# A change to a kernel

A Trainium2 kernel in raw Bass. Each change is traced through the code before it is run; then its result is given, and at the end why.

## The inputs

From the reference program:

~~~python
kernel_name = 'mk_vit_tower_d1_tok_img1024_r4_126472'
~~~

The reference program's inputs, by name, type and shape:

~~~text
x: float32 [16, 4, 128, 256]
L0_tok_w1: float32 [32, 128]
L0_tok_b1: float32 [32]
L0_tok_w2: float32 [512, 32]
L0_tok_b2: float32 [512]
L0_attn_Wq: float32 [256, 256]
L0_attn_Wk: float32 [256, 256]
L0_attn_Wv: float32 [256, 256]
L0_attn_Wo: float32 [256, 256]
L0_attn_rel_emb: float32 [32, 16]
L0_ffn_Wg: float32 [256, 8]
L0_ffn_bg: float32 [8]
L0_ffn_W1: float32 [8, 256, 1024]
L0_ffn_b1: float32 [8, 1024]
L0_ffn_W2: float32 [8, 1024, 256]
L0_ffn_b2: float32 [8, 256]
~~~

## The kernel

This version passes the check below. Parts that the changes do not touch are left out, as marked.

~~~python
from contextlib import ExitStack
import numpy as np
import concourse.bass as bass
from concourse import mybir
F32 = mybir.dt.float32
I32 = mybir.dt.int32
ALU = mybir.AluOpType
ACT = mybir.ActivationFunctionType
AX = mybir.AxisListType
P = 128
B, G, S, D = 16, 4, 128, 256
DC = D // P
HEADS, HD = 16, 16
HPC = P // HD
CH = 4
NCH = HEADS // CH
TOKH = 32
E, H, TOPK = 8, 1024, 2
HC = H // P
BUCKETS, MAX_DIST = 32, 128
LN_EPS = 1e-5
GATE_EPS = 1e-12
NG = 4
N_TOK = B * S
SLOTS = N_TOK * TOPK
TILES = SLOTS // P + E - 1
REGION = N_TOK + P
LROWS = (E * REGION + P) // P
FOLD = 16
META = 4
HIGHEST = 3.0e38
def relative_buckets():
    r = np.arange(-(S - 1), S)
    half, exact = BUCKETS // 2, BUCKETS // 4
    far = np.maximum(np.abs(r), 1).astype(np.float32) / np.float32(exact)
    far = np.log(far) / np.float32(np.log(MAX_DIST / exact)) * np.float32(half - exact)
    far = np.minimum(exact + far.astype(np.int32), half - 1)
    bucket = np.where(r > 0, half, 0) + np.where(np.abs(r) < exact, np.abs(r), far)
    return (np.arange(BUCKETS)[:, None] == bucket[None, :]).astype(np.float32)
def vit_layer_kernel(nc, x, tok_w1, tok_b1, tok_w2, tok_b2, Wq, Wk, Wv, Wo, rel_emb,
                     Wg, bg, W1, b1, W2, b2, out):
    rel_hot = nc.inline_tensor(relative_buckets(), "rel_hot").ap()
    NREL = 2 * S - 1
    rel_dram = nc.dram_tensor("rel_dram", [HEADS, NREL + 1], F32)
    xn_dram = nc.dram_tensor("xn_dram", [N_TOK, D], F32)
    meta_dram = nc.dram_tensor("meta_dram", [E * REGION + P, META], F32)
    y_dram = nc.dram_tensor("y_dram", [SLOTS + P, D], F32)
    with ExitStack() as ctx:
        def sb(name, shape, dt=F32):
            return ctx.enter_context(nc.sbuf_tensor(name, shape, dt))
        def ps(name):
            return ctx.enter_context(nc.psum_tensor(name, [P, 512], F32))
        def sem(name):
            return ctx.enter_context(nc.semaphore(name))
        w1s = sb("w1s", [P, E * DC * H])
        xw2 = sb("xw2", [P, B * G * D])
        x_v = xw2[:, :].rearrange("p (b g d) -> p b g d", b=B, g=G)
        h_all = sb("h_all", [P, B * D])
        relb = sb("relb", [P, HEADS * S])
        kbd = sb("kbd", [P, DC * HPC * S])
        v_s = sb("v_s", [P, D])
        ctx_n = sb("ctx_n", [P, D])
        prob = [sb(f"prob{i}", [P, HEADS * S]) for i in range(2)]
        pT = [sb(f"pT{i}", [P, CH * S]) for i in range(2)]
        wT = [sb(f"wT{i}", [P, DC * D]) for i in range(4)]
# ... lines 66 to 72 left out
        before = sb("before", [P, P])
# ... lines 74 to 93 left out
        seen = sb("seen", [P, E])
        pos = sb("pos", [P, NG * TOPK], I32)
        meta = sb("meta", [P, NG * TOPK * META])
        e_minus = sb("e_minus", [P, E])
        e_base = sb("e_base", [P, E])
        tokid = sb("tokid", [P, B])
        b1T = sb("b1T", [P, E * HC])
        c_n = sb("c_n", [1, E])
# ... lines 102 to 115 left out
        rel_mirror = kbd
        mirror = xn1[:, 0:P]
        sel = w1s[:, (E - 1) * DC * H:E * DC * H]
        w2T_tok = sel[0:TOKH, 0:G * P]
        w1T_tok = sel[:, 512:512 + TOKH]
        tl, te = sel[:, 576:576 + G * B], sel[:, 640:640 + G * B]
        xsum, tmx, tsm, trc = (sel[:, 704 + i * B:704 + (i + 1) * B] for i in range(4))
        tokh = sel[0:TOKH, 768:768 + B]
        padrecs = sel[:, 800:800 + LROWS * META]
        fold = w1s[:, (E - 2) * DC * H:(E - 1) * DC * H]
        folded = sel[:, 1540:1540 + B * FOLD]
        pad_slot = sel[:, 1400:1400 + LROWS].bitcast(I32)
        hpre = prob[0][:, 0:H]
        hT = prob[0][:, H:2 * H]
        xs = prob[1][:, 0:D]
        xsT = prob[1][:, D:2 * D]
        ysum = prob[1][:, 2 * D:3 * D]
        yout = prob[1][:, 3 * D:4 * D]
        ypair = w1s[:, 0:B * TOPK * D]
        metas = kbd[:, 0:TILES * META]
        c_ge, c_gt, c_w = (kbd[0:1, 256 + i * TILES * E:][:, 0:n] for i, n in enumerate(
            (TILES * E, TILES * E, E * E)))
        c_e, c_pass, c_in, c_ok, c_row = (kbd[0:1, 1280 + i * TILES:1280 + (i + 1) * TILES] for i in range(5))
        tile_no = kbd[0:1, 1536:1536 + TILES]
        incl = kbd[0:1, 1600:1600 + E * E]
        psS = [ps("psS0"), ps("psS1")]
        psP = [ps("psP0"), ps("psP1")]
        psQK = ps("psQK")
        psVO = ps("psVO")
        psCX = ps("psCX")
        psG = ps("psG")
        LGC, RKC = DC * S, DC * S + E
        x_in = [sem(f"x_in{i}") for i in range(B // NG)]
        small_in, relemb_in = sem("small_in"), sem("relemb_in")
        relrow_out = sem("relrow_out")
        rel_in = sem("rel_in")
        w1_in = sem("w1_in")
# ... lines 153 to 158 left out
        dv_const = sem("dv_const")
        setup_ps = sem("setup_ps")
        setup_sb = sem("setup_sb")
        rel_ps = sem("rel_ps")
        rel_sb = sem("rel_sb")
        xsum_ok, xpart, xpart_ok = sem("xsum_ok"), sem("xpart"), sem("xpart_ok")
        tokh_ps, tokh_sb = sem("tokh_ps"), sem("tokh_sb")
        tl_ps, tl_step, te_sb = sem("tl_ps"), sem("tl_step"), sem("te_sb")
        tok_first = sem("tok_first")
        tok_acc = sem("tok_acc")
        ln1, ln1_pow = sem("ln1"), sem("ln1_pow")
        cxT_ps, cxT_sb = sem("cxT_ps"), sem("cxT_sb")
        qk_ps, v_ps = sem("qk_ps"), sem("v_ps")
        qk_sb, v_sb = sem("qk_sb"), sem("v_sb")
        k_sb = [sem("k_sb0"), sem("k_sb1")]
        s_ps, s_min, s_exp, s_rcp = (sem(n) for n in ("s_ps", "s_min", "s_exp", "s_rcp"))
        pT_ps, pT_sb, pv_ps = sem("pT_ps"), sem("pT_sb"), sem("pv_ps")
        ctx_ok, o_ps, h2_sb = sem("ctx_ok"), sem("o_ps"), sem("h2_sb")
        ln2, ln2_pow, xn2_out = sem("ln2"), sem("ln2_pow"), sem("xn2_out")
        x2T_ps, x2T_sb, lg_ps, lg_sb = sem("x2T_ps"), sem("x2T_sb"), sem("lg_ps"), sem("lg_sb")
        gate_step, gate_exp, gate_exp_in = sem("gate_step"), sem("gate_exp"), sem("gate_exp_in")
        recs_out = sem("recs_out")
        rank_ps, pos_ok, scat = sem("rank_ps"), sem("pos_ok"), sem("scat")
        cnt_ps, cnt_step, tables_ok = sem("cnt_ps"), sem("cnt_step"), sem("tables_ok")
        pad_ok, pad_out, metas_in = sem("pad_ok"), sem("pad_out"), sem("metas_in")
        tok_now_ok, x_gath = sem("tok_now_ok"), sem("x_gath")
        xsT_ps, xsT_sb = sem("xsT_ps"), sem("xsT_sb")
        hid_ps, hid_sb = sem("hid_ps"), sem("hid_sb")
        hT_ps, hT_sb = sem("hT_ps"), sem("hT_sb")
        y_ps, y_step, y_sb, y_scat = sem("y_ps"), sem("y_step"), sem("y_sb"), sem("y_scat")
        pair_in = [sem(f"pair_in{i}") for i in range(B // NG)]
        add_step, fin_ok, fin_out = sem("add_step"), sem("fin_ok"), sem("fin_out")
        LN1_N = 4
        LN2_N = 4
        GATE_N = 28
        PICKS_AT = 25
        def hcol(b, n=1):
            return h_all[:, bass.ds(b * D, n * D)]
        def chunks(t, n, w):
            return t.rearrange("p (n w) -> p n w", n=n, w=w)
        def over(t, n):
            return t.unsqueeze(2).to_broadcast([t.shape[0], t.shape[1], n])
        def under(t, n):
            return t.unsqueeze(1).to_broadcast([t.shape[0], n, t.shape[1]])
        def later(b, n=0):
            return not isinstance(b, int) or b > n
        def mask_keys(eng, b, c):
            eng.wait_ge(qk_sb, b + 1)
            if later(b):
                eng.wait_ge(s_ps, NCH * b)
            eng.tensor_tensor(
                chunks(kbd[:, c * HPC * S:(c + 1) * HPC * S], HPC, S),
                under(qkT[:, (DC + c) * S:(DC + c + 1) * S], HPC), over(hmask[:, :], S), ALU.mult) \
                .then_inc(k_sb[c], 1)
        def own_wait(eng):
            eng.sem_inc(waited[eng.engine], 1)
        def part(t, a, b):
            return t.rearrange("p (g b) -> p g b", g=G)[:, :, a:b]
        block = ctx.enter_context(nc.Block())
        @block.sync
        def _(sp):
            for t, w in enumerate((Wq, Wk, Wv, Wo)):
                sp.dma_start(chunks(w_raw[t], DC, D), w.rearrange("(c p) i -> p c i", p=P)) \
                    .then_inc(small_in, 16)
            for b in range(B):
                if b == NG:
                    sp.wait_ge(relrow_out, 16)
                sp.dma_start(x_v[:, b], x[b].rearrange("g c d -> c g d")).then_inc(x_in[b // NG], 16)
            w1_v = w1s[:, :].rearrange("p (e c h) -> p e c h", e=E, c=DC)
            for e in range(E):
                if e == E - 2:
                    sp.wait_ge(xpart_ok, B // NG - 1)
                if e == E - 1:
                    sp.wait_ge(tl_step, 12)
                    sp.wait_ge(pad_out, 16)
                sp.dma_start(w1_v[:, e], W1[e].rearrange("(c p) h -> p c h", p=P)).then_inc(w1_in, 16)
            w2_e = xw2[:, :].rearrange("p (e c d) -> p e c d", e=E, c=HC)
            def store_xn2(b):
                sp.wait_ge(ln2, LN2_N * (b + 1))
                sp.dma_start(xn_dram.ap()[bass.ds(b * S, S), :], xn2[:, :]).then_inc(xn2_out, 16)
            with sp.Fori(0, E) as e:
                sp.wait_ge(tok_acc, (G - 1) * (2 * e + 2))
                sp.dma_start(w2_e[:, bass.ds(e, 1)], W2[bass.ds(e, 1)].rearrange(
                    "e (c p) d -> p e c d", p=P)).then_inc(w2_in, 16)
                for u in range(2):
                    store_xn2(2 * e + u)
            sp.wait_ge(s_min, NCH * B)
            sp.dma_start(relb[:, 0:E * D], b2.rearrange("e d -> (e d)").partition_broadcast(P)) \
                .then_inc(b2_in, 16)
            sp.wait_ge(tables_ok, 1)
            sp.wait_ge(scat, 16 * TOPK * B)
            def load_records(j):
                row = sp.value_load(tile_row[0:1, bass.ds(j, 1)], min_val=0, max_val=E * REGION)
                sp.dma_start(metas[:, bass.ds(j * META, META)],
                             meta_dram.ap()[bass.ds(row, P), :]).then_inc(metas_in, 16)
            load_records(0)
            with sp.Fori(1, TILES) as j:
                sp.wait_ge(metas_in, 16 * j)
                load_records(j)
            sp.wait_ge(y_scat, 16 * TILES)
            sp.wait_ge(hid_ps, TILES)
            y_pairs = y_dram.ap()[0:SLOTS, :].rearrange("(b p k) d -> p b (k d)", p=P, k=TOPK)
            y_v = ypair.rearrange("p (b n) -> p b n", b=B)
            for i in range(B // NG):
                sp.dma_start(y_v[:, NG * i:NG * i + NG], y_pairs[:, NG * i:NG * i + NG]) \
                    .then_inc(pair_in[i], 16)
            out_v = out.rearrange("b p d -> p b d")
            h_v = h_all[:, :].rearrange("p (b d) -> p b d", b=B)
            for i in range(B // NG):
                sp.wait_ge(fin_ok, i + 1)
                sp.dma_start(out_v[:, NG * i:NG * i + NG], h_v[:, NG * i:NG * i + NG]) \
                    .then_inc(fin_out, 16)
            sp.wait_ge(fin_out, 16 * (B // NG))
        @block.gpsimd
        def _(pool):
            pool.sem_inc(recs_out, 1)
            pool.memset(ident[:, :], 0.0).then_inc(gp_const, 1)
            pool.memset(mirror, 0.0).then_inc(gp_const, 1)
            pool.memset(before[:, :], 1.0).then_inc(gp_const, 1)
            pool.memset(hmask[:, :], -float(HD) ** -0.5).then_inc(gp_const, 1)
            pool.memset(padrecs[:, :], 0.0).then_inc(gp_const, 1)
            pool.wait_ge(gp_const, 5)
            pool.affine_select(out=ident[:, :], in_=ident[:, :], compare_op=ALU.not_equal, fill=1.0,
                               base=0, pattern=[[-1, P]], channel_multiplier=1).then_inc(gp_const, 1)
            pool.affine_select(out=mirror, in_=mirror, compare_op=ALU.not_equal, fill=1.0,
                               base=-(P - 1), pattern=[[1, P]], channel_multiplier=1).then_inc(gp_const, 1)
            pool.affine_select(out=before[:, :], in_=before[:, :], compare_op=ALU.is_gt, fill=0.0,
                               base=0, pattern=[[1, P]], channel_multiplier=-1).then_inc(gp_const, 1)
            pool.affine_select(out=hmask[:, :], in_=hmask[:, :], compare_op=ALU.is_ge, fill=0.0,
                               base=0, pattern=[[-HD, HPC]], channel_multiplier=1).then_inc(gp_const, 1)
            pool.iota(pad_slot, pattern=[[1, LROWS]], base=0, channel_multiplier=LROWS) \
                .then_inc(gp_const, 1)
            pool.iota(e_minus[:, :], pattern=[[1, E]], base=-E, channel_multiplier=0,
                      allow_small_or_imprecise_dtypes=True).then_inc(gp_const, 1)
            pool.iota(e_base[:, :], pattern=[[REGION, E]], base=0, channel_multiplier=0,
                      allow_small_or_imprecise_dtypes=True).then_inc(gp_const, 1)
            pool.iota(tokid[:, :], pattern=[[S, B]], base=0, channel_multiplier=1,
                      allow_small_or_imprecise_dtypes=True).then_inc(gp_const, 1)
            pool.wait_ge(gp_const, 9)
# ... lines 298 to 300 left out
            pool.wait_ge(pad_ok, 2)
            pool.dma_start(meta_dram.ap().rearrange("(p n) w -> p (n w)", p=P), padrecs) \
                .then_inc(pad_out, 16)
            def rstd_of(i, ln, n, done):
                pool.wait_ge(ln, n)
                pool.wait_ge(dv_const, 1)
                pool.tensor_tensor(rstd[i][:, :], ve[i][:, :], minus_half[:, :], ALU.pow) \
                    .then_inc(done, 1)
            def scatter_records(g, a, b):
                pool.wait_ge(pos_ok, g + 2)
                pool.wait_ge(pad_out, 16)
                own_wait(pool)
                for i in range(a, b):
                    pool.indirect_dma_start(
                        out=meta_dram.ap()[:, :],
                        out_offset=bass.IndirectOffsetOnAxis(ap=pos[:, i:i + 1], axis=0),
                        in_=meta[:, i * META:(i + 1) * META], in_offset=None).then_inc(scat, 16)
            def records_out(g):
                pool.wait_ge(scat, 16 * NG * TOPK * (g + 1))
                pool.sem_inc(recs_out, 1)
            def step(i, front=True, late=True, nxt=True, batch=None, half=0):
                if nxt:
                    rstd_of(0, ln1, LN1_N * (i + 1) + 3, ln1_pow)
                if front:
                    mask_keys(pool, i, 1)
                if late:
                    rstd_of(1, ln2, LN2_N * (i - 2) + 3, ln2_pow)
                if batch is not None:
                    scatter_records(batch, half * NG, (half + 1) * NG)
                    if half == TOPK - 1:
                        records_out(batch)
            def group(g, last=False):
                step(g * NG + 6)
                step(g * NG + 7, nxt=not last)
                step(g * NG + 8, front=not last, nxt=not last, batch=g, half=0)
                step(g * NG + 9, front=not last, nxt=not last, batch=g, half=1)
            fold_steps = [0]
            def fold_images(n):
                pool.wait_ge(x_in[n], 16 * NG)
                if n > 1:
                    pool.wait_ge(xpart_ok, n - 1)
                src, w = chunks(xw2[:, n * NG * G * D:(n + 1) * NG * G * D], NG, G * D), G * D // 2
                part_sums = chunks(fold, NG, w)
                while w >= FOLD:
                    dst = part_sums[:, :, 0:w] if w > FOLD else chunks(folded, B, FOLD)[:, n * NG:(n + 1) * NG]
                    i = pool.tensor_tensor(dst, src[:, :, 0:w], src[:, :, w:2 * w], ALU.add)
                    if w > FOLD:
                        i.then_inc(xpart, 1)
# ... lines 349 to 364 left out
            pool.iota(tile_no, pattern=[[1, TILES]], base=0, channel_multiplier=0,
                      allow_small_or_imprecise_dtypes=True).then_inc(gp_late, 1)
            pool.memset(incl, 1.0).then_inc(gp_late, 1)
            pool.wait_ge(gp_late, 2)
            pool.affine_select(out=incl, in_=incl, compare_op=ALU.is_ge, fill=0.0, base=0,
                               pattern=[[1, E], [-1, E]], channel_multiplier=0).then_inc(gp_late, 1)
            scatter_records(B // NG - 1, 0, NG * TOPK)
            def gather(j):
                pool.wait_ge(tok_now_ok, j + 1)
                own_wait(pool)
                pool.indirect_dma_start(
                    out=xs, out_offset=None, in_=xn_dram.ap()[:, :],
                    in_offset=bass.IndirectOffsetOnAxis(ap=tok_now[:, 0:1], axis=0)) \
                    .then_inc(x_gath, 16)
            def scatter(j):
                pool.wait_ge(y_sb, j + 2)
                own_wait(pool)
                pool.indirect_dma_start(
                    out=y_dram.ap()[:, :],
                    out_offset=bass.IndirectOffsetOnAxis(ap=dst_now[:, 0:1], axis=0),
                    in_=yout, in_offset=None).then_inc(y_scat, 16)
            pool.wait_ge(xn2_out, 16 * B)
            gather(0)
            pool.wait_ge(xsT_ps, 1)
            gather(1)
            pool.wait_ge(xsT_ps, 2)
            gather(2)
            with pool.Fori(1, TILES - 2) as j:
                pool.wait_ge(xsT_ps, j + 2)
                gather(j + 2)
                scatter(j - 1)
            scatter(TILES - 3)
            scatter(TILES - 2)
            scatter(TILES - 1)
        @block.scalar
        def _(act):
            act.dma_start(rel_hot_s, rel_hot).then_inc(relemb_in, 16)
            act.dma_start(rel_emb_s, rel_emb).then_inc(relemb_in, 16)
            act.dma_start(tok_w1_raw, tok_w1).then_inc(small_in, 16)
            act.dma_start(chunks(tok_w2_raw, G, TOKH), tok_w2.rearrange("(c g) h -> c g h", g=G)) \
                .then_inc(small_in, 16)
            act.dma_start(tb1[:, :], tok_b1.unsqueeze(1)).then_inc(small_in, 16)
            act.dma_start(tb2[:, :], tok_b2.rearrange("(c g) -> c g", g=G)).then_inc(small_in, 16)
            act.dma_start(b1_raw, b1.rearrange("e (c p) -> (e c) p", p=P)).then_inc(small_in, 16)
            act.dma_start(chunks(wg_s[:, :], DC, E), Wg.rearrange("(c p) e -> p c e", p=P)) \
                .then_inc(small_in, 16)
            act.dma_start(bg_s[:, :], bg.partition_broadcast(P)).then_inc(small_in, 16)
            act.wait_ge(rel_ps, 1)
            act.copy(rel_rows, psG[0:HEADS, 0:NREL]).then_inc(rel_sb, 1)
            act.wait_ge(rel_sb, 1)
            act.dma_start(rel_dram.ap()[:, 0:NREL], rel_rows).then_inc(relrow_out, 16)
            act.wait_ge(relrow_out, 16)
            act.dma_start(chunks(rel_mirror[:, :], HEADS, S),
                          bass.AP(rel_dram, 0, [(1, P), (NREL + 1, HEADS), (1, S)])) \
                .then_inc(rel_in, 16)
            def select_hidden(n, a, b):
                act.wait_ge(tokh_ps, n + 1)
                act.activation(tokh[:, a:b], psG[0:TOKH, 256 + a:256 + b], ACT.Gelu_apprx_tanh,
                               bias=tb1[:, 0:1], scale=1.0 / D).then_inc(tokh_sb, 1)
            def select_exps(n, a, b):
                act.wait_ge(tl_step, 6 * n + 3)
                act.activation(part(te, a, b), part(tl, a, b), ACT.Exp).then_inc(te_sb, 1)
            def first_group(b):
                act.wait_ge(tl_step, 6 if isinstance(b, int) and b < NG else 12)
                act.activation(hcol(b), xw2[:, bass.ds(b * (G * D), D)], ACT.Copy,
                               scale=tsel[:, bass.ds(b, 1)]).then_inc(tok_first, 1)
            def cxT_evac(b):
                act.wait_ge(cxT_ps, b + 1)
                if later(b):
                    act.wait_ge(v_ps, min(b, B) if isinstance(b, int) else b)
                if isinstance(b, int) and b > B:
                    act.wait_ge(o_ps, b - 2)
                lo = 0 if later(b, 1) else DC * S
                hi = DC * S if isinstance(b, int) and b >= B else 2 * DC * S
                act.copy(cxT[:, lo:hi], psCX[:, lo:hi]).then_inc(cxT_sb, 1)
            def qk_evac(b):
                act.wait_ge(qk_ps, b + 1)
                if later(b):
                    act.wait_ge(s_ps, NCH * b)
                act.copy(qkT[:, :], psQK[:, :]).then_inc(qk_sb, 1)
            def pT_evac(b, c):
                act.wait_ge(pT_ps, NCH * b + c + 1)
                if isinstance(b, int) and b == 0 and c < 2:
                    pass
                else:
                    act.wait_ge(pv_ps, NCH * b + c - 1)
                act.copy(pT[c % 2][:, :], psP[c % 2][:, :]).then_inc(pT_sb, 1)
# ... lines 452 to 463 left out
            def v_evac(b):
                act.wait_ge(v_ps, b + 1)
                if later(b):
                    act.wait_ge(pv_ps, NCH * b)
                if later(b, 1):
                    act.wait_ge(h2_sb, b - 1)
                act.copy(v_s[:, :], psVO[:, 0:D]).then_inc(v_sb, 1)
            def x2T_evac(b):
                act.wait_ge(x2T_ps, b + 1)
                if not (isinstance(b, int) and b == 0):
                    act.wait_ge(lg_ps, b)
                act.copy(x2T[:, :], psG[:, 0:DC * S]).then_inc(x2T_sb, 1)
            def step(i, u, front=True, back=True, late=True, nxt=True, batch=None):
                if nxt:
                    first_group(i + 1)
# ... lines 479 to 501 left out
            def gate_exps(g):
                act.wait_ge(gate_exp_in, g + 1)
                act.activation(gt["e"][:, :], gt["d"][:, :], ACT.Exp).then_inc(gate_exp, 1)
# ... lines 505 to 515 left out
            def group(g, last=False):
                step(g * NG + 6, 0, batch=g)
                step(g * NG + 7, 1, nxt=not last)
                step(g * NG + 8, 0, front=not last, nxt=not last)
                step(g * NG + 9, 1, front=not last, back=not last, nxt=not last)
# ... lines 521 to 527 left out
            def hidden_activation(j):
                e = act.value_load(tile_e[0:1, bass.ds(j, 1)], min_val=0, max_val=E - 1)
                act.wait_ge(y_ps, j + 1)
                for c in range(HC):
                    if c % 4 == 0:
                        act.wait_ge(hT_ps, 2 * j + c // 4 + 1)
                    i = act.activation(hT[:, c * P:(c + 1) * P], psP[c // 4][:, c % 4 * P:(c % 4 + 1) * P],
                                       ACT.Gelu, bias=b1T[:, bass.ds(e * HC + c, 1)])
                    if c % 4 == 3:
                        i.then_inc(hT_sb, 1)
# ... lines 538 to 541 left out
        def _(pe):
# ... lines 543 to 566 left out
            def select_hiddens(n, a, b):
                pe.wait_ge(xsum_ok, n + 1)
                pe.wait_ge(rel_sb, 1)
                pe.matmul(psG[0:TOKH, 256 + a:256 + b], w1T_tok[:, :], xsum[:, a:b], start=True, stop=True) \
                    .then_inc(tokh_ps, 1)
            def select_logits(n, a, b):
                pe.wait_ge(tokh_sb, n + 1)
                for g in range(G):
                    i = pe.matmul(psG[:, 288 + g * B + a:288 + g * B + b], w2T_tok[:, g * P:(g + 1) * P],
                                  tokh[:, a:b], start=True, stop=True)
                i.then_inc(tl_ps, 1)
# ... lines 578 to 601 left out
            def project_v(b):
                if later(b):
                    pe.wait_ge(v_sb, b)
                if later(b, 2):
                    pe.wait_ge(h2_sb, b - 2)
                for ic in range(DC):
                    i = pe.matmul(psVO[:, 0:D], x1T[:, ic * S:(ic + 1) * S], wT[2][:, ic * D:(ic + 1) * D],
                                  start=(ic == 0), stop=(ic == DC - 1))
                i.then_inc(v_ps, 1)
            def scores(b, c):
                if c % 2 == 0:
                    pe.wait_ge(k_sb[c // 2], b + 1)
                if isinstance(b, int) and b == 0 and c < 2:
                    pe.wait_ge(rel_sb, 5)
                else:
                    pe.wait_ge(s_min, NCH * b + c - 1)
                w = c // (NCH // DC)
                pe.matmul(psS[c % 2][:, :], qkT[:, w * S:(w + 1) * S], kbd[:, c * CH * S:(c + 1) * CH * S],
                          start=True, stop=True).then_inc(s_ps, 1)
            def context(b, u, c):
                pe.wait_ge(s_exp, NCH * b + c + 1)
                if c >= 2 or later(b):
                    pe.wait_ge(pT_sb, NCH * b + c - 1)
                pr = prob[u % 2]
                for n in range(CH):
                    h = c * CH + n
                    i = pe.transpose(psP[c % 2][:, n * S:(n + 1) * S], pr[:, h * S:(h + 1) * S], ident[:, :])
                i.then_inc(pT_ps, 1)
            def values(b, c):
                if c == 0:
                    pe.wait_ge(v_sb, b + 1)
                    pe.wait_ge(cxT_sb, min(b + 2, B + 1) if isinstance(b, int) else b + 2)
                pe.wait_ge(pT_sb, NCH * b + c + 1)
                for n in range(CH):
                    h = c * CH + n
                    i = pe.matmul(psCX[:, h * HD:(h + 1) * HD], pT[c % 2][:, n * S:(n + 1) * S],
                                  v_s[:, h * HD:(h + 1) * HD], start=True, stop=True)
                i.then_inc(pv_ps, 1)
            def out_project(b):
                pe.wait_ge(cxT_sb, b + 3)
                pe.wait_ge(v_sb, min(b + 2, B) if isinstance(b, int) else b + 2)
                if later(b):
                    pe.wait_ge(h2_sb, b)
                for ic in range(DC):
                    i = pe.matmul(psVO[:, D:2 * D], ctxT[:, ic * S:(ic + 1) * S], wT[3][:, ic * D:(ic + 1) * D],
                                  start=(ic == 0), stop=(ic == DC - 1))
                i.then_inc(o_ps, 1)
            def turn_xn2(b, batch):
                pe.wait_ge(ln2, LN2_N * (b + 1))
                if isinstance(b, int) and b == 0:
                    pe.wait_ge(tl_step, 1)
# ... lines 653 to 661 left out
            def gate_logits(b):
                pe.wait_ge(x2T_sb, b + 1)
                for c in range(DC):
                    i = pe.matmul(psG[:, LGC:LGC + E], x2T[:, c * S:(c + 1) * S], wg_s[:, c * E:(c + 1) * E],
                                  start=(c == 0), stop=(c == DC - 1))
                i.then_inc(lg_ps, 1)
            def ranks(g, last):
                pe.wait_ge(gate_step, GATE_N * g + PICKS_AT)
                pe.wait_ge(lg_sb, last)
                pe.matmul(psG[:, RKC:RKC + NG * E], before[:, :], gt["m"][:, :], start=True, stop=False)
                pe.matmul(psG[:, RKC:RKC + NG * E], ones[:, :], gt["pre"][:, :], start=False, stop=True) \
                    .then_inc(rank_ps, 1)
            def step(i, u, front=True, back=True, late=True, nxt=True, batch=None):
                if front:
                    project_qk(i)
# ... lines 677 to 720 left out
            def group(g, last=False):
                step(g * NG + 6, 0)
                step(g * NG + 7, 1, nxt=not last)
                step(g * NG + 8, 0, front=not last, nxt=not last, batch=g)
                step(g * NG + 9, 1, front=not last, back=not last, nxt=not last)
# ... lines 726 to 731 left out
            def turn_xs(j):
                pe.wait_ge(x_gath, 16 * (j + 1))
                pe.wait_ge(xsT_sb, j)
                for c in range(DC):
                    i = pe.transpose(psQK[:, c * P:(c + 1) * P], xs[:, c * P:(c + 1) * P], ident[:, :])
                i.then_inc(xsT_ps, 1)
            def hidden(j, e):
                pe.wait_ge(xsT_sb, j + 1)
                pe.wait_ge(hid_sb, j)
                for n in range(2):
                    for c in range(DC):
                        i = pe.matmul(psS[n][:, :], xsT[:, c * P:(c + 1) * P],
                                      w1s[:, bass.ds(e * (DC * H) + (c * H + n * 512), 512)],
                                      start=(c == 0), stop=(c == DC - 1))
                i.then_inc(hid_ps, 1)
            def turn_hidden(j):
                pe.wait_ge(hid_sb, j + 1)
                pe.wait_ge(hT_sb, 2 * j)
                for c in range(HC):
                    i = pe.transpose(psP[c // 4][:, c % 4 * P:(c % 4 + 1) * P], hpre[:, c * P:(c + 1) * P],
                                     ident[:, :])
                    if c % 4 == 3:
                        i.then_inc(hT_ps, 1)
            def second(j, e):
                pe.wait_ge(hT_sb, 2 * j + 2)
                pe.wait_ge(y_step, j + 1)
                for c in range(HC):
                    i = pe.matmul(psVO[:, 0:D], hT[:, c * P:(c + 1) * P],
                                  xw2[:, bass.ds(e * (HC * D) + c * D, D)],
                                  start=(c == 0), stop=(c == HC - 1))
                i.then_inc(y_ps, 1)
            def expert(j):
                return pe.value_load(tile_e[0:1, bass.ds(j, 1)], min_val=0, max_val=E - 1)
            pe.wait_ge(w1_in, 16 * E)
            pe.wait_ge(w2_in, 16 * E)
# ... lines 767 to 772 left out
                hidden(j, expert(j))
                turn_xs(j + 1)
                second(j - 1, expert(j - 1))
                turn_hidden(j)
            hidden(TILES - 1, expert(TILES - 1))
            second(TILES - 2, expert(TILES - 2))
            turn_hidden(TILES - 1)
            second(TILES - 1, expert(TILES - 1))
        @block.vector
        def _(dve):
            for s in (pos_ok, y_step, y_sb):
                dve.sem_inc(s, 1)
            dve.memset(minus_half[:, :], -0.5).then_inc(dv_const, 1)
            dve.memset(ones[:, :], 1.0)
            dve.memset(seen[:, :], 0.0).then_inc(dv_const, 1)
            dve.wait_ge(gp_const, 14)
            dve.tensor_scalar(pad_slot, pad_slot, P - 1, None, ALU.bitwise_and).then_inc(pad_ok, 1)
            dve.wait_ge(pad_ok, 1)
            dve.tensor_scalar(chunks(padrecs, LROWS, META)[:, :, 2:3], pad_slot.unsqueeze(2), float(SLOTS),
                              None, ALU.add).then_inc(pad_ok, 1)
            for t in range(4):
                dve.wait_ge(setup_ps, t + 1)
                dve.tensor_copy(wT[t][:, :], (psS + psP)[t][:, :]).then_inc(setup_sb, 1)
            dve.wait_ge(setup_ps, 5)
            dve.tensor_copy(w1T_tok[:, :], psQK[:, 0:TOKH])
            dve.tensor_copy(b1T[:, :], psQK[:, P:P + E * HC]).then_inc(setup_sb, 1)
            dve.wait_ge(setup_ps, 6)
            dve.tensor_copy(w2T_tok[:, :], psVO[0:TOKH, :]).then_inc(setup_sb, 1)
            dve.wait_ge(x_in[0], 16 * NG)
            dve.tensor_reduce(xsum[:, 0:NG], chunks(xw2[:, 0:NG * G * D], NG, G * D), AX.X, ALU.add) \
                .then_inc(xsum_ok, 1)
            for c in range(NCH):
                dve.wait_ge(rel_ps, c + 2)
                dve.tensor_scalar(relb[:, c * 512:(c + 1) * 512], (psS + psP)[c][:, :], -1.0, None,
                                  ALU.mult).then_inc(rel_sb, 1)
            def select_weights(n, a, b):
                k = 6 * n
                tl_v, te_v, ts_v = (part(t, a, b) for t in (tl, te, tsel[:, :]))
                by_image = lambda t: t.rearrange("p g b -> p b g")
                dve.wait_ge(tl_ps, n + 1)
                dve.tensor_tensor(tl_v, part(psG[:, 288:288 + G * B], a, b), over(tb2[:, :], b - a), ALU.add) \
                    .then_inc(tl_step, 1)
                dve.wait_ge(tl_step, k + 1)
# ... lines 816 to 818 left out
                dve.wait_ge(te_sb, n + 1)
                dve.tensor_reduce(tsm[:, a:b], by_image(te_v), AX.X, ALU.add).then_inc(tl_step, 1)
                dve.wait_ge(tl_step, k + 4)
                dve.reciprocal(trc[:, a:b], tsm[:, a:b]).then_inc(tl_step, 1)
                dve.wait_ge(tl_step, k + 5)
                dve.tensor_tensor(ts_v, te_v, under(trc[:, a:b], G), ALU.mult).then_inc(tl_step, 1)
                dve.wait_ge(tl_step, k + 6)
            def norm_stats(i, src, sm, n):
                own_wait(dve)
                dve.bn_stats(st[i][:, :], src).then_inc(sm, 1)
                dve.wait_ge(sm, n + 1)
                own_wait(dve)
                dve.bn_aggr(mv[i][:, :], st[i][:, :]).then_inc(sm, 1)
                dve.wait_ge(sm, n + 2)
                dve.tensor_scalar(ve[i][:, :], mv[i][:, 1:2], LN_EPS, None, ALU.add).then_inc(sm, 1)
            def norm_out(i, src, sm, powd, b, dst):
                dve.wait_ge(powd, b + 1)
                dve.tensor_scalar(dst, src, mv[i][:, 0:1], rstd[i][:, 0:1], ALU.subtract, ALU.mult) \
                    .then_inc(sm, 1)
            def select_groups(b):
                dve.wait_ge(tok_first, b + 1)
                for g in range(1, G):
                    if g > 1:
                        dve.wait_ge(tok_acc, (G - 1) * b + g - 1)
                    dve.scalar_tensor_tensor(out=hcol(b), in0=xw2[:, bass.ds(b * (G * D) + g * D, D)],
                                             scalar=tsel[:, bass.ds(b + g * B, 1)], in1=hcol(b),
                                             op0=ALU.mult, op1=ALU.add).then_inc(tok_acc, 1)
                dve.wait_ge(tok_acc, (G - 1) * (b + 1))
                norm_stats(0, hcol(b), ln1, LN1_N * b)
            def first_norm(b):
                if not (isinstance(b, int) and b == 0):
                    dve.wait_ge(cxT_ps, b)
                else:
                    dve.wait_ge(rel_ps, 1 + NCH)
                norm_out(0, hcol(b), ln1, ln1_pow, b, xn1[:, :])
# ... lines 854 to 867 left out
            def reciprocals(b, u):
                dve.wait_ge(s_exp, NCH * (b + 1))
                if later(b):
                    dve.wait_ge(ctx_ok, b)
                dve.reciprocal(srcp[:, :], ssum[:, HEADS * u:HEADS * (u + 1)]).then_inc(s_rcp, 1)
            def normalise(b):
                dve.wait_ge(s_rcp, b + 1)
                dve.wait_ge(pv_ps, NCH * (b + 1))
                if later(b):
                    dve.wait_ge(cxT_ps, b + 2)
                dve.tensor_tensor(chunks(ctx_n[:, :], HEADS, HD), chunks(psCX[:, 0:D], HEADS, HD),
                                  over(srcp[:, :], HD), ALU.mult).then_inc(ctx_ok, 1)
            def residual(b):
                dve.wait_ge(o_ps, b + 1)
                dve.wait_ge(v_ps, min(b + 3, B) if isinstance(b, int) else b + 3)
                dve.tensor_tensor(hcol(b), hcol(b), psVO[:, D:2 * D], ALU.add).then_inc(h2_sb, 1)
                dve.wait_ge(h2_sb, b + 1)
                norm_stats(1, hcol(b), ln2, LN2_N * b)
            def second_norm(b):
                if not (isinstance(b, int) and b == 0):
                    dve.wait_ge(xn2_out, 16 * b)
                    dve.wait_ge(x2T_ps, b)
                norm_out(1, hcol(b), ln2, ln2_pow, b, xn2[:, :])
            def keep_logits(b):
                dve.wait_ge(lg_ps, b + 1)
                dve.tensor_copy(lg_all[:, bass.ds(b * E, E)], psG[:, LGC:LGC + E]).then_inc(lg_sb, 1)
            def gv(n):
                return chunks(gt[n][:, :], NG, E)
            def counted(g, k0):
                k = [k0]
                def then(ins):
                    ins.then_inc(gate_step, 1)
                    k[0] += 1
                    dve.wait_ge(gate_step, GATE_N * g + k[0])
                return then, k
            def gate_inputs(g):
                then, k = counted(g, 0)
                dve.wait_ge(lg_sb, NG * (g + 1))
                then(dve.tensor_tensor(gv("lg"), chunks(lg_all[:, bass.ds(g * (NG * E), NG * E)], NG, E),
                                       under(bg_s[:, :], NG), ALU.add))
                then(dve.tensor_reduce(gs["mx"][:, :], gv("lg"), AX.X, ALU.max))
                dve.tensor_tensor(gv("d"), gv("lg"), over(gs["mx"][:, :], E), ALU.subtract) \
                    .then_inc(gate_exp_in, 1)
                assert k[0] == 2, k
            def gates(g):
                then, k = counted(g, 2)
                dve.wait_ge(gate_exp, g + 1)
                then(dve.tensor_reduce(gs["s"][:, :], gv("e"), AX.X, ALU.add))
                then(dve.reciprocal(gs["rc"][:, :], gs["s"][:, :]))
                then(dve.tensor_tensor(gv("g"), gv("e"), over(gs["rc"][:, :], E), ALU.mult))
                assert k[0] == 5, k
            def pick(then, src, top, index, hot):
                then(dve.tensor_reduce(gs[top][:, :], gv(src), AX.X, ALU.max))
                then(dve.tensor_tensor(gv("eq"), gv(src), over(gs[top][:, :], E), ALU.is_equal))
                then(dve.tensor_tensor(gv("c"), gv("eq"), under(e_minus[:, :], NG), ALU.mult))
                then(dve.tensor_reduce(gs[index][:, :], gv("c"), AX.X, ALU.min))
                then(dve.tensor_tensor(gv(hot), under(e_minus[:, :], NG), over(gs[index][:, :], E),
                                       ALU.is_equal))
            def first_pick(g):
                then, k = counted(g, 5)
                pick(then, "g", "m1", "i1", "h1")
                assert k[0] == 10, k
            def second_pick(g):
                then, k = counted(g, 10)
                then(dve.scalar_tensor_tensor(out=gt["g2"][:, :], in0=gt["h1"][:, :], scalar=-4.0,
                                              in1=gt["g"][:, :], op0=ALU.mult, op1=ALU.add))
                pick(then, "g2", "m2", "i2", "h2")
                assert k[0] == 16, k
            def records(g):
                then, k = counted(g, 16)
                then(dve.tensor_tensor(gs["gs"][:, :], gs["m1"][:, :], gs["m2"][:, :], ALU.add))
                then(dve.tensor_scalar(gs["gm"][:, :], gs["gs"][:, :], GATE_EPS, None, ALU.max))
                then(dve.reciprocal(gs["gr"][:, :], gs["gm"][:, :]))
                if later(g):
                    dve.wait_ge(recs_out, g + 1)
                rec = meta[:, :].rearrange("p (n k w) -> p n k w", n=NG, k=TOPK)
                for t, top in enumerate(("m1", "m2")):
                    dve.tensor_copy(rec[:, :, t, 0], tokid[:, bass.ds(g * NG, NG)])
                    dve.tensor_tensor(rec[:, :, t, 1], gs[top][:, :], gs["gr"][:, :], ALU.mult)
                    dve.tensor_scalar(rec[:, :, t, 2], tokid[:, bass.ds(g * NG, NG)], float(TOPK), float(t),
                                      ALU.mult, ALU.add)
                    dve.tensor_scalar(rec[:, :, t, 3], gs[top][:, :], 0.0, None, ALU.mult)
                assert k[0] == 19, k
            def picks(g):
                then, k = counted(g, 19)
                then(dve.tensor_tensor(gt["m"][:, :], gt["h1"][:, :], gt["h2"][:, :], ALU.add))
                then(dve.tensor_copy(gt["pre"][:, 0:E], seen[:, :]))
                for n in range(NG - 1):
                    then(dve.tensor_tensor(gt["pre"][:, (n + 1) * E:(n + 2) * E], gt["pre"][:, n * E:(n + 1) * E],
                                           gt["m"][:, n * E:(n + 1) * E], ALU.add))
                then(dve.tensor_tensor(seen[:, :], gt["pre"][:, (NG - 1) * E:NG * E],
                                       gt["m"][:, (NG - 1) * E:NG * E], ALU.add))
                assert k[0] == PICKS_AT, k
            def rows(g):
                then, k = counted(g, PICKS_AT)
                dve.wait_ge(rank_ps, g + 1)
                then(dve.tensor_tensor(gv("d"), chunks(psG[:, RKC:RKC + NG * E], NG, E),
                                       under(e_base[:, :], NG), ALU.add))
                dve.tensor_tensor(gt["eq"][:, :], gt["d"][:, :], gt["h1"][:, :], ALU.mult)
                then(dve.tensor_tensor(gt["c"][:, :], gt["d"][:, :], gt["h2"][:, :], ALU.mult))
                dve.tensor_reduce(gs["mx"][:, :], gv("eq"), AX.X, ALU.add)
                then(dve.tensor_reduce(gs["s"][:, :], gv("c"), AX.X, ALU.add))
                pos_v = pos[:, :].rearrange("p (n k) -> p n k", k=TOPK)
                dve.tensor_copy(pos_v[:, :, 0], gs["mx"][:, :])
                dve.tensor_copy(pos_v[:, :, 1], gs["s"][:, :]).then_inc(pos_ok, 1)
                assert k[0] == GATE_N, k
            def step(i, u, front=True, back=True, late=True, nxt=True, gate=None, pick_=None, place=None):
                if nxt:
                    select_groups(i + 1)
                if gate is not None:
                    gate_inputs(gate)
                if front:
                    mask_keys(dve, i, 0)
                if pick_ is not None:
                    second_pick(pick_)
                if late:
                    residual(i - 2)
                if nxt:
                    first_norm(i + 1)
                if place is not None:
                    rows(place)
                if back:
# ... lines 990 to 997 left out
                if front:
                    biased(i, u, 2)
                    biased(i, u, 3)
                if gate is not None:
                    gates(gate)
                    first_pick(gate)
# ... lines 1004 to 1020 left out
            def group(g, last=False):
                step(g * NG + 6, 0, gate=g)
                step(g * NG + 7, 1, nxt=not last, pick_=g)
                step(g * NG + 8, 0, front=not last, nxt=not last, place=g)
                step(g * NG + 9, 1, front=not last, back=not last, nxt=not last)
# ... lines 1026 to 1037 left out
            def then(ins):
                ins.then_inc(cnt_step, 1)
                n[0] += 1
                dve.wait_ge(cnt_step, n[0])
# ... lines 1042 to 1057 left out
            then(dve.tensor_tensor(c_in[:, :], tile_no[:, :], c_pass[:, :], ALU.subtract))
            then(dve.tensor_tensor(c_in[:, :], c_in[:, :], c_ok[:, :], ALU.mult))
            then(dve.scalar_tensor_tensor(out=c_row[:, :], in0=c_e[:, :], scalar=float(REGION), in1=c_in[:, :],
                                          op0=ALU.mult, op1=ALU.add))
            dve.tensor_copy(tile_row[:, :], c_row[:, :]).then_inc(tables_ok, 1)
            def token_numbers(j):
                dve.wait_ge(metas_in, 16 * (j + 1))
                dve.tensor_copy(tok_now[:, :], metas[:, bass.ds(j * META, 1)]).then_inc(tok_now_ok, 1)
            def xs_evac(j):
                dve.wait_ge(xsT_ps, j + 1)
                dve.wait_ge(hid_ps, j)
                dve.tensor_copy(xsT, psQK[:, 0:D]).then_inc(xsT_sb, 1)
            def hid_evac(j):
                dve.wait_ge(hid_ps, j + 1)
                dve.wait_ge(hT_ps, 2 * j)
                for n in range(2):
                    i = dve.tensor_copy(hpre[:, n * 512:(n + 1) * 512], psS[n][:, :])
                i.then_inc(hid_sb, 1)
            def result(j, e):
                dve.wait_ge(y_ps, j + 2)
                dve.wait_ge(y_sb, j + 1)
                dve.tensor_tensor(ysum, psVO[:, 0:D], relb[:, bass.ds(e * D, D)], ALU.add).then_inc(y_step, 1)
                dve.wait_ge(y_step, j + 2)
                if not (isinstance(j, int) and j == 0):
                    dve.wait_ge(y_scat, 16 * j)
                dve.tensor_copy(dst_now[:, :], metas[:, bass.ds(j * META + 2, 1)])
                dve.tensor_scalar(yout, ysum, metas[:, bass.ds(j * META + 1, 1)], None, ALU.mult) \
                    .then_inc(y_sb, 1)
            def expert(j):
                return dve.value_load(tile_e[0:1, bass.ds(j, 1)], min_val=0, max_val=E - 1)
            dve.wait_ge(tables_ok, 1)
            dve.wait_ge(b2_in, 16)
            def next_tokens(j):
                dve.wait_ge(x_gath, 16 * j)
                token_numbers(j)
# ... lines 1093 to 1095 left out
            hid_evac(0)
            next_tokens(2)
            xs_evac(1)
            hid_evac(1)
            next_tokens(3)
            xs_evac(2)
            result(0, expert(0))
            with dve.Fori(2, TILES - 2) as j:
                hid_evac(j)
                next_tokens(j + 2)
                xs_evac(j + 1)
                result(j - 1, expert(j - 1))
            hid_evac(TILES - 2)
            xs_evac(TILES - 1)
            result(TILES - 3, expert(TILES - 3))
            hid_evac(TILES - 1)
            result(TILES - 2, expert(TILES - 2))
            result(TILES - 1, expert(TILES - 1))
            for i in range(B // NG):
                a, n_ = NG * i, NG
                pair = ypair[:, a * TOPK * D:(a + n_) * TOPK * D].rearrange(
                    "p (b k d) -> p b k d", b=n_, k=TOPK)
                hv = h_all[:, a * D:(a + n_) * D].rearrange("p (b d) -> p b d", b=n_)
                dve.wait_ge(pair_in[i], 16)
                dve.tensor_tensor(hv, hv, pair[:, :, 0], ALU.add).then_inc(add_step, 1)
                dve.wait_ge(add_step, i + 1)
                dve.tensor_tensor(hv, hv, pair[:, :, 1], ALU.add).then_inc(fin_ok, 1)
_INS = ['x', 'L0_tok_w1', 'L0_tok_b1', 'L0_tok_w2', 'L0_tok_b2', 'L0_attn_Wq', 'L0_attn_Wk', 'L0_attn_Wv',
        'L0_attn_Wo', 'L0_attn_rel_emb', 'L0_ffn_Wg', 'L0_ffn_bg', 'L0_ffn_W1', 'L0_ffn_b1', 'L0_ffn_W2',
        'L0_ffn_b2']
def kernel(**inputs):
    import concourse.bacc as bacc
    from concourse.bass_utils import run_bass_kernel_spmd
    nc = bacc.Bacc("TRN2", target_bir_lowering=False, num_devices=1)
    arrays, args = {}, []
    for name in _INS:
        a = np.ascontiguousarray(inputs[name])
        arrays[f"in_{name}"] = a
        args.append(nc.dram_tensor(f"in_{name}", a.shape, mybir.dt.from_np(a.dtype), kind="ExternalInput").ap())
    args.append(nc.dram_tensor("out_0", (B, S, D), F32, kind="ExternalOutput").ap())
    vit_layer_kernel(nc, *args)
    r = run_bass_kernel_spmd(nc, [arrays], core_ids=[0])
    return r.results[0]["out_0"]
~~~

## The check

Each version is built for the chip and then run in the instruction-level simulator with its race detector on. The run must end, and the outputs must be finite and agree with the reference within bounds. A version can fail by a data race, a semaphore race, a deadlock, NaN or inf, wrong values, a read of memory that it has not written, or a refusal by the build. The simulator fills memory that was never written with NaN and refuses most reads of bytes that still belong to an earlier tile.

## Change 1, to the kernel above

~~~diff
--- before.py
+++ after.py
@@ -382,7 +382,7 @@
                 pool.indirect_dma_start(
                     out=y_dram.ap()[:, :],
                     out_offset=bass.IndirectOffsetOnAxis(ap=dst_now[:, 0:1], axis=0),
-                    in_=yout, in_offset=None).then_inc(y_scat, 16)
+                    in_=yout, in_offset=None, compute_op=ALU.add).then_inc(y_scat, 16)
             pool.wait_ge(xn2_out, 16 * B)
             gather(0)
             pool.wait_ge(xsT_ps, 1)
~~~

### Trace

1. The diff has one hunk. In `scatter(j)` on the gpsimd queue, the indirect DMA from `yout` into `y_dram` gains `compute_op=ALU.add`. The destination rows (through `dst_now[:, 0:1]`), the source `yout` ([128, 256] fp32) and the increment `y_scat` by 16 keep their form. The store becomes a read of the `y_dram` rows, an add, and a write back.

2. Legality. Is an accumulating DMA allowed on this queue? The Trainium skill's DMA page ties per-element accumulate to the software path issued from GpSimd, and `pool.indirect_dma_start` is on it. Source and destination are both F32, so no cast is involved. Nothing printed gives the build a reason to refuse.

3. Order between scatters. Can two accumulates touch the same row while both are in flight? `result(j)` runs `dve.wait_ge(y_scat, 16 * j)` before it writes `dst_now` and `yout` and increments `y_sb`. `scatter(j)` waits `y_sb >= j + 2`.
   - j = 0: `y_sb` starts at 1 by `dve.sem_inc`, so `result(0)` brings it to 2 and `scatter(0)` goes.
   - j = 1: `result(1)` waits for 16, the full count of scatter 0, then brings `y_sb` to 3.
   - With TILES = 4096/128 + 7 = 39, the last is j = 38: `result(38)` waits for 608 = 16 * 38, and `scatter(38)` waits for 40.
   Each accumulate therefore starts after the previous one has landed. The DMA page's warning about accumulates beside another access of the same bytes is met by that wait.

4. Duplicate rows inside one scatter. The DMA page says duplicates in one accumulate lose addends. Pad records hold `pad_slot & 127` plus SLOTS = 4096, where `pad_slot` is the flat record row. A tile reads 128 consecutive rows through `bass.ds(row, P)`, so its pads have distinct residues. Real records hold token * 2 + t, one slot for each choice of a token, below 4096. The indices within one tile are distinct. Pad rows do recur between tiles, but step 3 orders those.

5. Initial contents of the destination. What does the first add read? `y_dram = nc.dram_tensor("y_dram", [SLOTS + P, D], F32)` is an internal tensor with no initial data. The printed accesses to it are the out operand in `scatter` and the later load `y_pairs = y_dram.ap()[0:SLOTS, :]`. The only printed prefill by DMA is of `meta_dram` from `padrecs`; `y_dram` has none. The setup queues show image, weight and bias loads, and stores to `rel_dram` and `xn_dram`, none of them to `y_dram`. Before the change the scatter overwrote every real slot, so initial contents did not matter.

6. The first trip by hand. `scatter(0)` takes expert 0's first rows, for example token 5 with slot 10. The accumulate reads `y_dram` row 10, which no instruction has written and which the simulator holds as NaN. NaN + yout = NaN, and that is written back. Each real slot is named by one record, so a middle tile such as j = 20 meets its own untouched rows in the same way. At j = 38 any real or pad row touched for the first time is also NaN, and pad rows already touched remain NaN.

7. Does it reach the output? After `sp.wait_ge(y_scat, 16 * TILES)`, that is 624, the sync queue loads `y_pairs` into `ypair`. The vector engine then runs `dve.tensor_tensor(hv, hv, pair[:, :, 0], ALU.add)` and the same for `pair[:, :, 1]`. `h_all` becomes NaN and is stored to `out`. No max or select stands between.

8. Left-out lines. Parts of `fold_images`, `step`, and the other helpers are not printed, along with some setup lines. The printed uses of `y_dram` leave it without an initial value; no guess is made about hidden lines.

9. Other places. Waits and counts are unchanged: `y_scat` still rises by 16 for each scatter, and `gather` keeps its own semaphore `x_gath`. So neither a hang nor a semaphore race is introduced. The load of `y_pairs` follows the complete `y_scat` count, which closes a data race there.

10. Weighing. The certain fault on every schedule is the add onto unwritten DRAM, met at `scatter(0)`. It could be named as a read of unwritten memory, but `y_dram` is filled with NaN and the add onto it is not refused, so what surfaces is NaN in `y_dram` and then in `out_0`. Had the memory held zeros, the sums would be right, since each real slot receives one addend; that is the small chance of a pass. The forecast is a failure by NaN.

Verdict before the run: it produces NaN or inf (chance of passing: 6 in 100).

### Result

The version produced NaN or inf.

~~~text
NonfiniteError: y_dram has 262144 nan elements, 100%
~~~

## Trying a fix

Steps 5 and 6 found this fault. The message names `y_dram`, and 262144 = 4 * 128 * 2 * 256 matches one `y_pairs` load of NG images, all NaN. A repair has to zero every row before `scatter(0)`; `padrecs`, still zero after its memset, serves as source.

~~~diff
--- before.py
+++ after.py
@@ -187,4 +187,5 @@
         hT_ps, hT_sb = sem("hT_ps"), sem("hT_sb")
         y_ps, y_step, y_sb, y_scat = sem("y_ps"), sem("y_step"), sem("y_sb"), sem("y_scat")
+        y_zero = sem("y_zero")
         pair_in = [sem(f"pair_in{i}") for i in range(B // NG)]
         add_step, fin_ok, fin_out = sem("add_step"), sem("fin_ok"), sem("fin_out")
@@ -221,4 +222,7 @@
                 sp.dma_start(chunks(w_raw[t], DC, D), w.rearrange("(c p) i -> p c i", p=P)) \
                     .then_inc(small_in, 16)
+            sp.wait_ge(gp_const, 5)
+            sp.dma_start(y_dram.ap().rearrange("(p n) d -> p n d", p=P),
+                         under(padrecs[:, 0:D], (SLOTS + P) // P)).then_inc(y_zero, 16)
             for b in range(B):
                 if b == NG:
@@ -385,4 +389,5 @@
                     in_=yout, in_offset=None, compute_op=ALU.add).then_inc(y_scat, 16)
             pool.wait_ge(xn2_out, 16 * B)
+            pool.wait_ge(y_zero, 16)
             gather(0)
             pool.wait_ge(xsT_ps, 1)
@@ -787,4 +792,5 @@
             dve.memset(seen[:, :], 0.0).then_inc(dv_const, 1)
             dve.wait_ge(gp_const, 14)
+            dve.wait_ge(y_zero, 16)
             dve.tensor_scalar(pad_slot, pad_slot, P - 1, None, ALU.bitwise_and).then_inc(pad_ok, 1)
             dve.wait_ge(pad_ok, 1)
~~~

One DMA writes 128 * 33 = 4224 rows, pads included, with zeros. The vector queue waits for it before changing `padrecs`, and gpsimd before `scatter(0)`. Its only wait is for `gp_const` at 5, which the first five memsets of gpsimd raise without waiting, so no cycle is visible. Each real slot then gets one addend. The risks are the build's handling of the zero-step source and left-out users of `gp_const` or `padrecs`; both look small. Chance of passing: 88 in 100.

The patched version passed the check.

The pass bears out that zeroed rows make the accumulate correct in the simulator; the patched version was not run on a chip. The patch cures the fault and keeps the add. The try said that a repair has to zero every row; only the rows below `SLOTS`, which `y_pairs` reads, need it, since no printed line loads the pad rows. The patch also adds order: image loads queue behind `gp_const`, and vector setup waits for the zero store. The pool wait on `y_zero` adds no order, because `pad_ok` at 2 already implies it. No run tested the hunks singly.

## Why change 1 failed

The rule comes from the code and the check's NaN fill: an accumulate needs an initialised destination in every row whose sum is read later. Before the change the plain scatter was protected because it overwrote each real row. A chip would be harmed too (not run): the Trainium skill's page on DMA bandwidth and descriptors says an accumulate reads its destination, so whatever DRAM held would be added.

The trace in hindsight. The forecast was right. Step 5 decided it, by finding no initial value for `y_dram`, and step 6 followed it to the first add.

Step 7 is likely false in "`h_all` becomes NaN and is stored to `out`": the message names `y_dram` with the element count of one pair load, so the run likely stopped there. Step 10 repeats this with "and then in `out_0`".

The counts 39, 608, 40 and 624 hold. Step 8 left the unseen lines open; the result settles that none of them initialises the elements of `y_dram` that the message counts. It also settles step 2, since the build accepted the accumulate. The pass of the patched version bears out step 10's remark that zeros in the memory would give right sums. The trace named no second fault.

To carry over. When a DMA store into a DRAM tensor becomes an accumulate, find the write that initialises every row whose sum is read later, and what puts that write before the first accumulate into the row.
